# A change to a kernel

A Trainium2 kernel in Tile for eight cores. Each change is traced through the code before it is run; then its result is given, and at the end why.

## The inputs

From the reference program:

~~~python
kernel_name = 'mk_sandwich_d1_jaxref_r4_f5bb2b'
~~~

The reference program's inputs, by name, type and shape, before any split over the cores:

~~~text
L0_attn_x: bfloat16 [8, 512, 256]
L0_attn_Wqk_t: bfloat16 [256, 256]
L0_attn_Wv_t: bfloat16 [256, 256]
L0_attn_Wo_t: bfloat16 [256, 256]
L0_attn_tau_t: bfloat16 [16, 1, 1]
L0_attn_Wqk_c: bfloat16 [256, 256]
L0_attn_Wv_c: bfloat16 [256, 256]
L0_attn_Wo_c: bfloat16 [256, 256]
L0_attn_tau_c: bfloat16 [8, 1, 1]
L0_attn_ln1_w: bfloat16 [256]
L0_attn_ln1_b: bfloat16 [256]
L0_attn_ln2_w: bfloat16 [256]
L0_attn_ln2_b: bfloat16 [256]
L0_attn_gamma1: bfloat16 [256]
L0_attn_gamma2: bfloat16 [256]
L0_ffn_w_router: bfloat16 [256, 8]
L0_ffn_w1: bfloat16 [8, 256, 1024]
L0_ffn_b1: bfloat16 [8, 1024]
L0_ffn_w2: bfloat16 [8, 1024, 256]
L0_ffn_b2: bfloat16 [8, 256]
~~~

## The kernel

This version passes the check below.

~~~python
import concourse.bass as bass
from concourse import mybir
from concourse.libnrt import TRN2_NUM_CORES_PER_NODE as NODE
from concourse.libnrt import PhysicalAddress, get_dma_mask_from_physical, logical_to_physical_core_id
BF = mybir.dt.bfloat16
F = mybir.dt.float32
U32 = mybir.dt.uint32
I16 = mybir.dt.int16
I32 = mybir.dt.int32
ET = mybir.EngineType
A = mybir.AluOpType
AF = mybir.ActivationFunctionType
X = mybir.AxisListType.X
EPS = 1e-5
NSB = 8
WHY = "counts of this core's 512 tokens, bounded by construction"
def phys(logical, node):
    return logical_to_physical_core_id(logical, node, trn_type="TRN2")
def mask(src, dst, node):
    return get_dma_mask_from_physical(phys(src, node), phys(dst, node))
def input_shard_spec():
    return {"L0_attn_x": (("core_a", "core_b", "hbm"), None, None)}
def kernel(tc, ins, outs):
    nc = tc.nc
    def behind(inst, prev):
        tc.add_manual_dep(inst.ins, prev.ins.name, mybir.DependencyInfo(mybir.DependencyClass.NoSync, mybir.DependencyReason.DATA))
    with tc.tile_pool(name="cp", bufs=1) as cp, tc.tile_pool(name="sp", bufs=2) as sp:
        ap_cm = tc.tile_pool(name="ap", bufs=2)
        wp = ap_cm.__enter__()
        pp_cm = tc.tile_pool(name="pp", bufs=1, space=bass.MemoryType.PSUM)
        pp = pp_cm.__enter__()
        n_ps = [0]
        def big(dt=F):
            n_ps[0] += 1
            return pp.tile([128, 1024 if dt == F else 2048], dt, name=f"big{n_ps[0]}", tag="big", bufs=3)
        def sm(dt=F):
            n_ps[0] += 1
            return pp.tile([128, 512 if dt == F else 1024], dt, name=f"sm{n_ps[0]}", tag="sm", bufs=2)
        nc.scalar.preload_act_table_set("natural_log_exp_and_others")
        x = cp.tile([128, 4, 256], BF, name="x")
        nc.sync.dma_start(out=x[:], in_=ins["L0_attn_x"][0].rearrange("(t p) d -> p t d", p=128))
        rows = cp.tile([88, 128], BF, name="rows")
        tau_b = cp.tile([128, 16], BF, name="tau_b")
        nc.sync.dma_start(out=tau_b[:], in_=ins["L0_attn_tau_t"].rearrange("h a b -> (a b h)").partition_broadcast(128))
        for i, n in enumerate(["L0_attn_ln1_w", "L0_attn_ln1_b", "L0_attn_ln2_w", "L0_attn_ln2_b"]):
            nc.sync.dma_start(out=rows[64 + 2 * i : 66 + 2 * i, :], in_=ins[n].rearrange("(k p) -> k p", p=128))
        nc.sync.dma_start(out=rows[0:64, :], in_=ins["L0_ffn_b1"].rearrange("e (m p) -> (e m) p", p=128))
        nc.sync.dma_start(out=rows[72:88, :], in_=ins["L0_ffn_b2"].rearrange("e (k p) -> (e k) p", p=128))
        def loadw(name, dst):
            nc.sync.dma_start(out=dst, in_=ins[name].rearrange("(k p) e -> p k e", p=128))
        wt = wp.tile([128, 2, 512], BF, name="wt", bufs=1)
        loadw("L0_attn_Wqk_t", wt[:, :, 0:256])
        loadw("L0_attn_Wv_t", wt[:, :, 256:512])
        wo_t = wp.tile([128, 2, 264], BF, name="wo_t", bufs=1)
        loadw("L0_attn_Wo_t", wo_t[:, :, 0:256])
        gam = wp.tile([128, 2, 256], BF, name="gam", bufs=1)
        nc.sync.dma_start(out=gam[:, 0, :], in_=ins["L0_attn_gamma1"][:].partition_broadcast(128))
        nc.sync.dma_start(out=gam[:, 1, :], in_=ins["L0_attn_gamma2"][:].partition_broadcast(128))
        wqk_c = wp.tile([128, 2, 256], BF, name="wqk_c", bufs=1)
        loadw("L0_attn_Wqk_c", wqk_c[:])
        wv_c = wp.tile([128, 2, 256], BF, name="wv_c", bufs=1)
        loadw("L0_attn_Wv_c", wv_c[:])
        wo_c = wp.tile([128, 2, 264], BF, name="wo_c", bufs=1)
        loadw("L0_attn_Wo_c", wo_c[:, :, 0:256])
        tauc_b = cp.tile([128, 8], BF, name="tauc_b")
        nc.sync.dma_start(out=tauc_b[:], in_=ins["L0_attn_tau_c"].rearrange("h a b -> (a b h)").partition_broadcast(128))
        wr = cp.tile([128, 2, 8], BF, name="wr")
        loadw("L0_ffn_w_router", wr[:])
        w1 = cp.tile([128, 8, 2, 1024], BF, name="w1")
        w2 = cp.tile([128, 8, 8, 256], BF, name="w2")
        for e in range(8):
            nc.sync.dma_start(out=w1[:, e, :, :], in_=ins["L0_ffn_w1"][e].rearrange("(k p) h -> p k h", p=128))
            nc.sync.dma_start(out=w2[:, e, :, :], in_=ins["L0_ffn_w2"][e].rearrange("(k p) h -> p k h", p=128))
        ident = cp.tile([128, 128], BF, name="ident")
        nc.gpsimd.memset(ident[:], 1.0)
        nc.gpsimd.affine_select(out=ident[:], in_=ident[:], compare_op=A.is_equal, fill=0.0, base=0,
                                pattern=[[-1, 128]], channel_multiplier=1)
        epst = cp.tile([128, 1], F, name="epst")
        nc.gpsimd.memset(epst[:], EPS)
        qA = wp.tile([128, 4, 16, 32], BF, name="qA", bufs=1)
        qB = wp.tile([128, 4, 16, 32], BF, name="qB", bufs=1)
        nc.gpsimd.memset(qA[:, :, :, 16:32], 0.0)
        nc.gpsimd.memset(qA[:, :, :, 19:22], 1.0)
        nc.gpsimd.memset(qB[:, :, :, 16:32], 0.0)
        nc.gpsimd.memset(qB[:, :, :, 16:19], 1.0)
        V = wp.tile([128, 4, 16, 17], BF, name="V", bufs=1)
        nc.gpsimd.memset(V[:, :, :, 16:17], 1.0)
        onesF = wp.tile([128, 128], F, name="onesF", bufs=1)
        nc.gpsimd.memset(onesF[:], 1.0)
        cmask = wp.tile([128, 128], F, name="cmask", bufs=1)
        nc.gpsimd.memset(cmask[:], -1e30)
        for hh in range(4):
            nc.gpsimd.memset(cmask[32 * hh : 32 * hh + 32, 32 * hh : 32 * hh + 32], 0.0)
        iota8 = cp.tile([128, 4, 8], F, name="iota8")
        for e in range(8):
            nc.gpsimd.memset(iota8[:, :, e : e + 1], float(e))
        utri = cp.tile([128, 128], BF, name="utri")
        nc.gpsimd.memset(utri[:], 1.0)
        nc.gpsimd.affine_select(out=utri[:], in_=utri[:], compare_op=A.is_gt, fill=0.0, base=0,
                                pattern=[[1, 128]], channel_multiplier=-1)
        onesB = cp.tile([128, 128], BF, name="onesB")
        nc.gpsimd.memset(onesB[:], 1.0)
        iota1 = cp.tile([128, 512], I16, name="iota1")
        nc.gpsimd.iota(iota1[:], pattern=[[1, 512]], base=0, channel_multiplier=0)
        every = cp.tile([128, 4, 8, 256], BF, name="every")
        xg = cp.tile([128, 2, 2, 1024], BF, name="xg")
        yeb = [cp.tile([128, 2, 1024], BF, name=f"ye{i}") for i in range(2)]
        def stats(src, name):
            mv = cp.tile([128, 4, 2], F, name="mv" + name)
            for t in range(4):
                st = sp.tile([128, 6], F, name="st", tag="st", bufs=4)
                nc.vector.bn_stats(out=st[:], in_=src(t))
                nc.vector.bn_aggr(out=mv[:, t, :], in_=st[:])
            return mv
        def rstd(var, name):
            r = cp.tile([128, 4, 1], F, name="r" + name)
            nc.scalar.activation(r[:], var, AF.Ln, bias=epst[:])
            nc.scalar.activation(r[:], r[:], AF.Exp, scale=-0.5)
            return r
        mv0 = stats(lambda t: x[:, t, :], "0")
        r0 = rstd(mv0[:, :, 1:2], "0")
        var1 = cp.tile([128, 4, 1], F, name="var1")
        nc.vector.tensor_tensor(out=var1[:], in0=mv0[:, :, 1:2], in1=r0[:], op=A.mult)
        nc.vector.tensor_tensor(out=var1[:], in0=var1[:], in1=r0[:], op=A.mult)
        r1 = rstd(var1[:], "1")
        nc.vector.tensor_tensor(out=r1[:], in0=r1[:], in1=r0[:], op=A.mult)
        st16 = cp.tile([128, 16], F, name="st16")
        nc.vector.tensor_scalar(out=st16[:], in0=tau_b[:], scalar1=-0.25, scalar2=1e-30, op0=A.mult, op1=A.max)
        nc.vector.scalar_tensor_tensor(out=st16[:], in0=tau_b[:], scalar=0.25, in1=st16[:], op0=A.mult, op1=A.max)
        nc.scalar.activation(st16[:], st16[:], AF.Ln)
        nc.scalar.activation(st16[:], st16[:], AF.Exp, scale=0.5)
        for k in range(2):
            wv_ = wt[:, k, 0:256].rearrange("p (h d) -> p h d", d=16)
            nc.vector.tensor_tensor(out=wv_, in0=wv_, in1=st16[:].unsqueeze(2).to_broadcast([128, 16, 16]), op=A.mult)
        for k in range(2):
            nc.gpsimd.tensor_tensor(out=wo_t[:, k, 0:256], in0=wo_t[:, k, 0:256], in1=gam[:, 0, :], op=A.mult)
            nc.gpsimd.tensor_tensor(out=wo_c[:, k, 0:256], in0=wo_c[:, k, 0:256], in1=gam[:, 1, :], op=A.mult)
        vec = cp.tile([128, 88], F, name="vec")
        vps = sm(BF)
        nc.tensor.transpose(vps[:, 0:88], rows[:], ident[0:88, 0:88])
        nc.vector.tensor_copy(out=vec[:], in_=vps[:, 0:88])
        xh = wp.tile([128, 4, 256], BF, name="xh", bufs=1)
        for t in range(4):
            nc.vector.tensor_scalar(out=xh[:, t, :], in0=x[:, t, :], scalar1=mv0[:, t, 0:1], scalar2=r1[:, t, :],
                                    op0=A.subtract, op1=A.mult)
        def ln_transpose(src, iw, ib, name):
            lnT = wp.tile([128, 2, 512], BF, name=name, bufs=1)
            for k in range(2):
                ps = sm(BF)
                for t in range(4):
                    nc.tensor.transpose(ps[:, t * 128 : t * 128 + 128], src[:, t, k * 128 : k * 128 + 128], ident[:])
                if iw is None:
                    nc.vector.tensor_copy(out=lnT[:, k, :], in_=ps[:, 0:512])
                else:
                    nc.vector.tensor_scalar(out=lnT[:, k, :], in0=ps[:, 0:512], scalar1=vec[:, iw + k : iw + k + 1],
                                            scalar2=vec[:, ib + k : ib + k + 1], op0=A.mult, op1=A.add)
            return lnT
        lnT = ln_transpose(xh, 64, 66, "lnT")
        q2 = cp.tile([128, 4, 16], F, name="q2")
        for t in range(4):
            ps = sm()
            for k in range(2):
                nc.tensor.matmul(ps[:], lhsT=lnT[:, k, t * 128 : t * 128 + 128], rhs=wt[:, k, :], start=k == 0, stop=k == 1)
            qs = ps[:, 0:256].rearrange("p (h d) -> p h d", d=16)
            nc.scalar.copy(out=qA[:, t, :, 0:16], in_=qs)
            nc.scalar.copy(out=qB[:, t, :, 0:16], in_=qs)
            nc.vector.tensor_copy(out=V[:, t, :, 0:16], in_=ps[:, 256:512].rearrange("p (h d) -> p h d", d=16))
            sq = wp.tile([128, 16, 16], F, name="sq", tag="sq")
            nc.vector.tensor_tensor(out=sq[:], in0=qA[:, t, :, 0:16], in1=qA[:, t, :, 0:16], op=A.mult)
            nc.vector.reduce_sum(out=q2[:, t, :], in_=sq[:], axis=X)
        rem = cp.tile([128, 4, 16], F, name="rem")
        nc.vector.tensor_scalar(out=q2[:], in0=q2[:], scalar1=-0.5, scalar2=None, op0=A.mult)
        nc.vector.tensor_copy(out=qA[:, :, :, 16:17].rearrange("p t h o -> p t (h o)"), in_=q2[:])
        nc.vector.tensor_tensor(out=rem[:], in0=q2[:], in1=qA[:, :, :, 16:17].rearrange("p t h o -> p t (h o)"), op=A.subtract)
        nc.vector.tensor_copy(out=qA[:, :, :, 17:18].rearrange("p t h o -> p t (h o)"), in_=rem[:])
        nc.vector.tensor_tensor(out=rem[:], in0=rem[:], in1=qA[:, :, :, 17:18].rearrange("p t h o -> p t (h o)"), op=A.subtract)
        nc.vector.tensor_copy(out=qA[:, :, :, 18:19].rearrange("p t h o -> p t (h o)"), in_=rem[:])
        nc.vector.tensor_copy(out=qB[:, :, :, 19:22].rearrange("p t h o -> p (t h) o"),
                              in_=qA[:, :, :, 16:19].rearrange("p t h o -> p (t h) o"))
        aT = wp.tile([128, 4, 512], BF, name="aT", bufs=1)
        bT = wp.tile([128, 4, 512], BF, name="bT", bufs=1)
        for gp in range(2):
            for src, dst in ((qA, aT), (qB, bT)):
                ps = sm(BF)
                for gi in range(2):
                    for t in range(4):
                        nc.tensor.transpose(
                            ps[:, gi * 512 + t * 128 : gi * 512 + t * 128 + 128],
                            src[:, t, (2 * gp + gi) * 4 : (2 * gp + gi) * 4 + 4, :].rearrange("p h d -> p (h d)"), ident[:])
                nc.vector.tensor_copy(out=dst[:, 2 * gp : 2 * gp + 2, :].rearrange("p g n -> p (g n)"), in_=ps[:])
        y0h = wp.tile([128, 4, 256], BF, name="y0h", bufs=1)
        y0l = wp.tile([128, 4, 256], BF, name="y0l", bufs=1)
        Xc = cp.tile([128, 4, 8], F, name="Xc")
        XR = cp.tile([128, 4, 8], F, name="XR")
        csb = cp.tile([128, 8], F, name="csb")
        tauc = cp.tile([128, 2], F, name="tauc")
        def side():
            y0 = wp.tile([128, 4, 256], F, name="y0", bufs=1)
            for t in range(4):
                nc.vector.tensor_scalar(out=y0[:, t, :], in0=x[:, t, :], scalar1=mv0[:, t, 0:1], scalar2=r0[:, t, :],
                                        op0=A.subtract, op1=A.mult)
                nc.gpsimd.tensor_copy(out=y0h[:, t, :], in_=y0[:, t, :])
                nc.gpsimd.tensor_tensor(out=y0l[:, t, :], in0=y0[:, t, :], in1=y0h[:, t, :], op=A.subtract)
            nc.gpsimd.memset(xg[:, :, :, 512:1024], 0.0)
            for i in range(2):
                nc.gpsimd.memset(yeb[i][:], 0.0)
            for hh in range(4):
                nc.vector.tensor_scalar(out=tauc[32 * hh : 32 * hh + 32, :], in0=tauc_b[32 * hh : 32 * hh + 32, hh:8:4],
                                        scalar1=2.0 * 512.0 ** -0.5, scalar2=None, op0=A.mult)
            xT = ln_transpose(x, None, None, "xT")
            ps = sm()
            for t in range(4):
                for k in range(2):
                    nc.tensor.matmul(ps[:, t * 8 : t * 8 + 8], lhsT=xT[:, k, t * 128 : t * 128 + 128], rhs=wr[:, k, :],
                                     start=k == 0, stop=k == 1)
            for k in range(2):
                nc.tensor.matmul(ps[:, 32:40], lhsT=onesB[:], rhs=wr[:, k, :], start=k == 0, stop=k == 1)
            nc.vector.tensor_copy(out=csb[:], in_=ps[:, 32:40])
            for t in range(4):
                nc.vector.tensor_scalar(out=XR[:, t, :], in0=csb[:], scalar1=mv0[:, t, 0:1], scalar2=None, op0=A.mult)
            nc.vector.tensor_tensor(out=Xc[:].rearrange("p t e -> p (t e)"), in0=ps[:, 0:32],
                                    in1=XR[:].rearrange("p t e -> p (t e)"), op=A.subtract)
            nc.vector.tensor_tensor(out=XR[:], in0=Xc[:], in1=r0[:].to_broadcast([128, 4, 8]), op=A.mult)
            for w in (wo_t, wo_c):
                wT = wp.tile([128, 2, 256], BF, name="wT", tag="wT")
                ps = sm(BF)
                for k in range(2):
                    for j in range(2):
                        nc.tensor.transpose(ps[:, j * 256 + k * 128 : j * 256 + k * 128 + 128], w[:, k, j * 128 : j * 128 + 128], ident[:])
                nc.vector.tensor_copy(out=wT[:].rearrange("p j d -> p (j d)"), in_=ps[:, 0:512])
                ps = sm()
                for k in range(2):
                    for j in range(2):
                        nc.tensor.matmul(ps[:, k * 8 : k * 8 + 8], lhsT=wT[:, j, k * 128 : k * 128 + 128], rhs=wr[:, j, :],
                                         start=j == 0, stop=j == 1)
                nc.vector.tensor_copy(out=w[:, :, 256:264], in_=ps[:, 0:16].rearrange("p (k e) -> p k e", e=8))
        att = wp.tile([128, 4, 256], BF, name="att", bufs=1)
        for g in range(4):
            if g == 1:
                side()
            av = sm()
            avv = av[:, 0:272].rearrange("p (t h d) -> p t h d", t=4, h=4)
            for hp in range(2):
                Es = []
                for jb in range(4):
                    ps = big()
                    for i in range(2):
                        o = 32 * (2 * hp + i)
                        nc.tensor.matmul(ps[:, i * 512 : i * 512 + 512], lhsT=aT[o : o + 32, g, jb * 128 : jb * 128 + 128],
                                         rhs=bT[o : o + 32, g, :], start=True, stop=True)
                    E = wp.tile([128, 2, 512], BF, name="E", tag="E", bufs=10)
                    nc.scalar.activation(E[:].rearrange("p a n -> p (a n)"), ps[:], AF.Exp, scale=2.0)
                    Es.append(E)
                for i in range(2):
                    for ib in range(4):
                        for jb in range(4):
                            nc.tensor.matmul(avv[:, ib, 2 * hp + i, :], lhsT=Es[jb][:, i, ib * 128 : ib * 128 + 128],
                                             rhs=V[:, jb, 4 * g + 2 * hp + i, :], start=jb == 0, stop=jb == 3)
            rc = wp.tile([128, 4, 4, 1], F, name="rc", tag="rc")
            nc.vector.reciprocal(out=rc[:], in_=avv[:, :, :, 16:17])
            nc.vector.tensor_tensor(out=att[:, :, g * 64 : g * 64 + 64].rearrange("p t (h d) -> p t h d", h=4),
                                    in0=avv[:, :, :, 0:16], in1=rc[:].to_broadcast([128, 4, 4, 16]), op=A.mult)
        def lntiles(name):
            return (cp.tile([128, 4, 2], F, name="mv" + name), cp.tile([128, 4, 1], F, name="r" + name),
                    cp.tile([128, 4, 1], F, name="nm" + name))
        def bn(src, mv, t):
            st = sp.tile([128, 6], F, name="st", tag="st", bufs=4)
            nc.vector.bn_stats(out=st[:], in_=src)
            nc.vector.bn_aggr(out=mv[:, t, :], in_=st[:])
        def rs(h, r, var, scale=1.0):
            hs = slice(2 * h, 2 * h + 2)
            nc.scalar.activation(r[:, hs, :], var[:, hs, :], AF.Ln, bias=epst[:], scale=scale)
            nc.scalar.activation(r[:, hs, :], r[:, hs, :], AF.Exp, scale=-0.5)
        def neg(h, nmr, mean, r):
            hs = slice(2 * h, 2 * h + 2)
            nc.vector.scalar_tensor_tensor(out=nmr[:, hs, :], in0=mean[:, hs, :], scalar=-1.0, in1=r[:, hs, :], op0=A.mult, op1=A.mult)
        Yb = [big(), big()]
        def Yv(t, n=256):
            return Yb[t // 2][:, (t % 2) * 512 : (t % 2) * 512 + n]
        gb = big()
        def warm(n, cols=512):
            for _ in range(n):
                nc.tensor.matmul(gb[:, 512 : 512 + cols], lhsT=ident[:], rhs=wt[:, 0, 0:cols], start=True, stop=True, skip_group_check=True)
        attT = wp.tile([128, 2, 512], BF, name="attT", bufs=1)
        lcT = wp.tile([128, 2, 512], BF, name="lcT", bufs=1)
        qc = wp.tile([128, 4, 256], BF, name="qc", bufs=1)
        GI = wp.tile([128, 2, 128], F, name="GI", bufs=1)
        vT = wp.tile([128, 2, 512], BF, name="vT", bufs=1)
        L = wp.tile([128, 2, 128], F, name="L", bufs=1)
        nmx = cp.tile([128, 2], F, name="nmx")
        Pc = wp.tile([128, 2, 128], BF, name="Pc", bufs=1)
        den = cp.tile([128, 2], F, name="den")
        PW = wp.tile([128, 2, 264], BF, name="PW", bufs=1)
        mv2, r2, nm2 = lntiles("2")
        mv3, r3, nm3 = lntiles("3")
        _, r4, nm4 = lntiles("4")
        lgs = wp.tile([128, 4, 8], F, name="lgs", bufs=1)
        mc = wp.tile([128, 4, 8], F, name="mc", bufs=1)
        mx = cp.tile([128, 4, 8], F, name="mx")
        mi = cp.tile([128, 4, 8], U32, name="mi")
        x1 = cp.tile([128, 4, 256], F, name="x1")
        zh = cp.tile([128, 4, 256], BF, name="zh")
        ss = cp.tile([128, 4, 2, 2, 8], BF, name="ss")
        sf = cp.tile([128, 4, 2, 8], F, name="sf")
        mif = cp.tile([128, 4, 2], F, name="mif")
        nmc = cp.tile([128, 4, 1], F, name="nmc")
        v4 = cp.tile([128, 4, 1], F, name="v4")
        pr = cp.tile([128, 4, 8], F, name="pr")
        ps_ = cp.tile([128, 4, 1], F, name="ps_")
        gw = cp.tile([128, 4, 2], F, name="gw")
        cnti = cp.tile([1, 32], I32, name="cnti")
        cntf = cp.tile([1, 32], F, name="cntf")
        gg = cp.tile([128, 4, 2], F, name="gg")
        sq = ss[:].rearrange("p t a j e -> p t a (j e)")
        def tsl(t):
            return slice(t * 128, t * 128 + 128)
        for k in range(2):
            ps = sm(BF)
            for t in range(4):
                nc.tensor.transpose(ps[:, tsl(t)], att[:, t, k * 128 : k * 128 + 128], ident[:])
            nc.vector.tensor_copy(out=attT[:, k, 0:256], in_=ps[:, 0:256])
            nc.scalar.copy(out=attT[:, k, 256:512], in_=ps[:, 256:512])
            if k == 0:
                for t in range(4):
                    nc.tensor.matmul(Yv(t), lhsT=ident[:], rhs=y0h[:, t, :], start=True, stop=False, skip_group_check=True)
                    nc.tensor.matmul(Yv(t), lhsT=ident[:], rhs=y0l[:, t, :], start=False, stop=False, skip_group_check=True)
                    nc.tensor.matmul(Yv(t, 264), lhsT=attT[:, 0, tsl(t)], rhs=wo_t[:, 0, :], start=False, stop=False, skip_group_check=True)
        ALL = {ET.PE, ET.DVE, ET.Activation}
        with tc.manual_schedule(engines=ALL):
            for t in range(4):
                nc.tensor.matmul(Yv(t, 264), lhsT=attT[:, 1, tsl(t)], rhs=wo_t[:, 1, :], start=False, stop=True, skip_group_check=True)
            warm(4)
            bn(Yv(0), mv2, 0)
            bn(Yv(1), mv2, 1)
            rs(0, r2, mv2[:, :, 1:2])
            bn(Yv(2), mv2, 2)
            neg(0, nm2, mv2[:, :, 0:1], r2)
            bn(Yv(3), mv2, 3)
            tpp = [sm(BF), sm(BF)]
            def norm2(t):
                if t % 2 == 0:
                    nc.vector.tensor_scalar(out=xh[:, t, :], in0=Yv(t), scalar1=mv2[:, t, 0:1], scalar2=r2[:, t, :],
                                            op0=A.subtract, op1=A.mult)
                else:
                    nc.scalar.activation(xh[:, t, :], Yv(t), AF.Identity, scale=r2[:, t, :], bias=nm2[:, t, :])
                for k in range(2):
                    o = k * 256 + t % 2 * 128
                    nc.tensor.transpose(tpp[t // 2][:, o : o + 128], xh[:, t, k * 128 : k * 128 + 128], ident[:])
            def evac2(h):
                nc.vector.tensor_scalar(out=lcT[:, 0, h * 256 : h * 256 + 256], in0=tpp[h][:, 0:256], scalar1=vec[:, 68:69],
                                        scalar2=vec[:, 70:71], op0=A.mult, op1=A.add)
                nc.scalar.activation(lcT[:, 1, h * 256 : h * 256 + 256], tpp[h][:, 256:512], AF.Identity, scale=vec[:, 69:70],
                                     bias=vec[:, 71:72])
            def qk2(h):
                qps = sm()
                for i in range(2):
                    for k in range(2):
                        nc.tensor.matmul(qps[:, i * 256 : i * 256 + 256], lhsT=lcT[:, k, tsl(2 * h + i)], rhs=wqk_c[:, k, :],
                                         start=k == 0, stop=k == 1)
                nc.vector.tensor_copy(out=qc[:, 2 * h, :], in_=qps[:, 0:256])
                nc.scalar.copy(out=qc[:, 2 * h + 1, :], in_=qps[:, 256:512])
            norm2(0)
            norm2(1)
            rs(1, r2, mv2[:, :, 1:2])
            neg(1, nm2, mv2[:, :, 0:1], r2)
            norm2(2)
            norm2(3)
            evac2(0)
            evac2(1)
            qk2(0)
            qk2(1)
            gps = gb[:, 0:256]
            for t in range(4):
                for m in range(2):
                    nc.tensor.matmul(gps[:, tsl(m)], lhsT=qc[:, t, tsl(m)], rhs=qc[:, t, tsl(m)], start=t == 0 and m == 0, stop=t == 3,
                                     skip_group_check=True)
            nc.vector.scalar_tensor_tensor(out=GI[:], in0=gps.rearrange("p (m c) -> p m c", m=2), scalar=-0.5,
                                           in1=ident[:].unsqueeze(1).to_broadcast([128, 2, 128]), op0=A.mult, op1=A.mult)
            vps = [sm(), sm()]
            for m in range(2):
                for k in range(2):
                    nc.tensor.matmul(vps[m][:], lhsT=wv_c[:, k, tsl(m)], rhs=lcT[:, k, :], start=k == 0, stop=k == 1)
                nc.scalar.copy(out=vT[:, m, :], in_=vps[m][:])
                if m == 0:
                    nc.tensor.matmul(gps, lhsT=onesF[:], rhs=GI[:].rearrange("p m c -> p (m c)"), start=False, stop=True,
                                     skip_group_check=True)
            warm(3)
            for m in range(2):
                nc.vector.scalar_tensor_tensor(out=L[:, m, :], in0=gps[:, tsl(m)], scalar=tauc[:, m : m + 1], in1=cmask[:],
                                               op0=A.mult, op1=A.add)
                nc.vector.tensor_reduce(out=nmx[:, m : m + 1], in_=L[:, m, :], axis=X, op=A.max, negate=True)
                nc.scalar.activation(Pc[:, m, :], L[:, m, :], AF.Exp, bias=nmx[:, m : m + 1], accum_out=den[:, m : m + 1])
            for m in range(2):
                nc.vector.reciprocal(out=den[:, m : m + 1], in_=den[:, m : m + 1])
                nc.vector.tensor_scalar(out=Pc[:, m, :], in0=Pc[:, m, :], scalar1=den[:, m : m + 1], scalar2=None, op0=A.mult)
                ps = sm()
                nc.tensor.matmul(ps[:, 0:264], lhsT=Pc[:, m, :], rhs=wo_c[:, m, :], start=True, stop=True)
                if m == 0:
                    nc.scalar.copy(out=PW[:, m, :], in_=ps[:, 0:264])
                else:
                    nc.vector.tensor_copy(out=PW[:, m, 0:128], in_=ps[:, 0:128])
                    nc.scalar.copy(out=PW[:, m, 128:264], in_=ps[:, 128:264])
            for m in range(2):
                for t in range(4):
                    nc.tensor.matmul(Yv(t, 264), lhsT=vT[:, m, tsl(t)], rhs=PW[:, m, :], start=False, stop=m == 1, skip_group_check=True)
            warm(7)
            for t in range(4):
                bn(Yv(t), mv3, t)
                if t % 2 == 1:
                    rs(t // 2, r3, mv3[:, :, 1:2])
            nc.vector.tensor_tensor(out=mc[:], in0=mv3[:, :, 0:1].to_broadcast([128, 4, 8]),
                                    in1=csb[:].unsqueeze(1).to_broadcast([128, 4, 8]), op=A.mult)
            nc.vector.tensor_tensor(out=mc[:], in0=XR[:], in1=mc[:], op=A.subtract)
            for h in range(2):
                hs = slice(2 * h, 2 * h + 2)
                ext = Yb[h][:].rearrange("p (t n) -> p t n", t=2)[:, :, 256:264]
                nc.vector.tensor_tensor(out=mc[:, hs, :], in0=ext, in1=mc[:, hs, :], op=A.add)
            nc.vector.tensor_tensor(out=mc[:], in0=mc[:], in1=r3[:].to_broadcast([128, 4, 8]), op=A.mult)
            nc.vector.tensor_tensor(out=lgs[:], in0=mc[:], in1=Xc[:], op=A.add)
            for t in range(4):
                nc.vector.max(out=mx[:, t, :], in_=lgs[:, t, :])
            for t in range(4):
                nc.vector.max_index(out=mi[:, t, :], in_max=mx[:, t, :], in_values=lgs[:, t, :])
            nc.vector.tensor_copy(out=mif[:], in_=mi[:, :, 0:2])
            ib = mif[:].unsqueeze(3).to_broadcast([128, 4, 2, 8])
            iota8b = iota8[:].unsqueeze(2).to_broadcast([128, 4, 2, 8])
            nc.vector.tensor_tensor(out=ss[:, :, 0, :, :], in0=iota8b, in1=ib, op=A.is_equal)
            nc.vector.tensor_tensor(out=ss[:, :, 1, :, :], in0=iota8b, in1=ib, op=A.is_gt)
            pos = sm()
            pv = pos[:, 0:64].rearrange("p (t a) -> p t a", t=4)
            nc.tensor.matmul(pv, lhsT=utri[:], rhs=sq[:, :, 0, :], start=True, stop=False, skip_group_check=True)
            for i in range(1, 4):
                nc.tensor.matmul(pv[:, i:4, :], lhsT=onesB[:], rhs=sq[:, 0 : 4 - i, 0, :], start=False, stop=False, skip_group_check=True)
            for i in range(4):
                nc.tensor.matmul(pv, lhsT=onesB[:], rhs=sq[:, i, 1, :].unsqueeze(1).to_broadcast([128, 4, 16]), start=False, stop=i == 3,
                                 skip_group_check=True)
            pos2 = sm()
            for i in range(4):
                nc.tensor.matmul(pos2[:, 0:32], lhsT=onesB[:], rhs=ss[:, i].rearrange("p a j e -> p (a j e)"), start=i == 0, stop=i == 3)
            warm(4)
            neg_all = nc.vector.scalar_tensor_tensor(out=nm3[:], in0=mv3[:, :, 0:1], scalar=-1.0, in1=r3[:], op0=A.mult, op1=A.mult)
            nc.vector.tensor_tensor(out=nmc[:], in0=nm3[:], in1=mv0[:, :, 0:1], op=A.subtract)
            sqd = wp.tile([128, 256], F, name="sqd", bufs=1)
            def x1u(t):
                nc.vector.scalar_tensor_tensor(out=x1[:, t, :], in0=Yv(t), scalar=r3[:, t, :], in1=x[:, t, :], op0=A.mult, op1=A.add)
                nc.scalar.activation(sqd[:], x1[:, t, :], AF.Square, bias=nmc[:, t, :], accum_out=v4[:, t, :])
            def zh_(t, act):
                if act:
                    nc.scalar.activation(zh[:, t, :], x1[:, t, :], AF.Identity, scale=r4[:, t, :], bias=nm4[:, t, :])
                else:
                    nc.vector.tensor_scalar(out=zh[:, t, :], in0=x1[:, t, :], scalar1=r4[:, t, :], scalar2=nm4[:, t, :],
                                            op0=A.mult, op1=A.add)
            def nm4_(h):
                hs = slice(2 * h, 2 * h + 2)
                nc.vector.tensor_tensor(out=nm4[:, hs, :], in0=nmc[:, hs, :], in1=r4[:, hs, :], op=A.mult)
            x1u(0)
            x1u(1)
            rs(0, r4, v4, 1.0 / 256)
            nc.vector.tensor_tensor(out=sf[:].rearrange("p t j e -> p t (j e)"), in0=pv, in1=sq[:, :, 0, :], op=A.mult)
            nc.vector.reduce_sum(out=gg[:], in_=sf[:], axis=X)
            P = cp.tile([128, 2, 4, 512], BF, name="P", bufs=1)
            def P_(j, t):
                nc.vector.tensor_scalar(out=P[:, j, t, :], in0=iota1[:], scalar1=gg[:, t, j : j + 1], scalar2=None, op0=A.is_equal)
            x1u(2)
            x1u(3)
            rs(1, r4, v4, 1.0 / 256)
            nm4_(0)
            zh_(0, True)
            P_(0, 0)
            P_(0, 1)
            nm4_(1)
            zh_(1, True)
            zh_(2, False)
            P_(0, 2)
            zh_(3, True)
            P_(0, 3)
            nc.vector.tensor_copy(out=cntf[:], in_=pos2[0:1, 0:32])
            nc.vector.tensor_tensor(out=cnti[:, 8:16], in0=cntf[:, 0:8], in1=cntf[:, 8:16], op=A.add)
            nc.vector.tensor_scalar(out=cnti[:, 8:16], in0=cnti[:, 8:16], scalar1=1.0, scalar2=None, op0=A.max)
            nc.vector.tensor_copy(out=cnti[:, 0:8], in_=cntf[:, 0:8])
            nc.vector.tensor_copy(out=cnti[:, 16:32], in_=cntf[:, 16:32])
            P_(1, 0)
            P_(1, 1)
            nc.vector.tensor_tensor(out=pr[:], in0=mx[:], in1=mx[:, :, 0:1].to_broadcast([128, 4, 8]), op=A.subtract)
            nc.vector.tensor_tensor(out=pr[:], in0=pr[:], in1=r4[:].to_broadcast([128, 4, 8]), op=A.mult)
            last_exp = nc.scalar.activation(pr[:], pr[:], AF.Exp)
            nc.scalar.preload_act_table_set("gelu_apprx_tanh_and_others")
            P_(1, 2)
            P_(1, 3)
        pp_cm.__exit__(None, None, None)
        ap_cm.__exit__(None, None, None)
        ap_cm = tc.tile_pool(name="fw", bufs=2, reuse_waits="tile")
        wp = ap_cm.__enter__()
        pp_cm = tc.tile_pool(name="fp", bufs=1, space=bass.MemoryType.PSUM, reuse_waits="tile")
        fp = pp_cm.__enter__()
        def ft(tag, bufs, dt=F):
            n_ps[0] += 1
            return fp.tile([128, 512 if dt == F else 1024], dt, name=f"f{n_ps[0]}", tag=tag, bufs=bufs)
        def regs(lo, engines, mn, mx_):
            return nc.values_load_multi_w_load_instructions(cnti[0:1, lo : lo + 8], engines=engines, min_val=mn, max_val=mx_,
                                                            skip_runtime_bounds_check_because=WHY)[1]
        Pw = wp.tile([128, 2, 4, 512], BF, name="Pw", bufs=1)
        with tc.manual_schedule(engines=ALL):
            cT_ = regs(8, [ET.PE, ET.Activation, ET.DVE], 1, 512)
            cA = regs(0, [ET.DVE], 0, 512)
            sA = regs(16, [ET.DVE], 0, 512)
            sB = regs(24, [ET.DVE], 0, 512)
            shp = {}
            for key, eng in (("pe", nc.tensor), ("act", nc.scalar), ("dve", nc.vector)):
                shp[key] = [eng.shape_register(e) for e in range(8)]
                for e0 in range(0, 8, 4):
                    eng.move_shape(shp[key][e0 : e0 + 4], [[(1, cT_[e])] for e in range(e0, e0 + 4)])
            gx = [ft("h", 4) for _ in range(4)]
            for j in range(2):
                for t in range(4):
                    for k in range(2):
                        nc.tensor.matmul(gx[2 * j + k][:], lhsT=zh[:, t, k * 128 : k * 128 + 128], rhs=P[:, j, t, :], start=t == 0, stop=t == 3)
                if j == 0:
                    nc.scalar.copy(out=xg[:, 1, 0, 0:512], in_=gx[1][:])
                    nc.vector.tensor_copy(out=xg[:, 0, 0, 0:512], in_=gx[0][:])
                else:
                    for k in range(2):
                        nc.scalar.copy(out=xg[:, k, 1, 256:512], in_=gx[2 + k][:, 256:512])
                        nc.vector.tensor_copy(out=xg[:, k, 1, 0:256], in_=gx[2 + k][:, 0:256])
            nc.vector.reduce_sum(out=ps_[:], in_=pr[:], axis=X)
            nc.vector.reciprocal(out=ps_[:], in_=ps_[:])
            nc.vector.tensor_tensor(out=gw[:], in0=pr[:, :, 0:2], in1=ps_[:].to_broadcast([128, 4, 2]), op=A.mult)
        for t in range(4):
            nc.gpsimd.tensor_scalar(out=x1[:, t, :], in0=x1[:, t, :], scalar1=nm3[:, t, :], scalar2=None, op0=A.add)
        for j in range(2):
            for t in range(4):
                nc.gpsimd.tensor_scalar(out=Pw[:, j, t, :], in0=iota1[:], scalar1=gg[:, t, j : j + 1], scalar2=gw[:, t, j : j + 1],
                                        op0=A.is_equal, op1=A.mult)
        PT = wp.tile([128, NSB, 512], BF, name="PTs", bufs=1)
        yS = wp.tile([128, 2, 2, 1024], BF, name="yS", bufs=1)
        xes, hTs, ypss = {}, {}, {}
        def take(e):
            xes[e] = wp.tile([128, 2, 1024], BF, name="xe", tag="xe", bufs=3)
            nc.vector.tensor_copy(out=xes[e][:, :, 0:512], in_=xg[:, :, 0, bass.ds(sA[e], 512)])
            nc.vector.tensor_copy(out=xes[e][:, :, bass.ds(cA[e], 512)], in_=xg[:, :, 1, bass.ds(sB[e], 512)])
        def ffn1(e, m):
            if m == 0:
                hTs[e] = wp.tile([128, 8, 512], BF, name="hT", tag="hT", bufs=2)
            pe, ac = shp["pe"][e], shp["act"][e]
            ps = ft("h", 4)
            for k in range(2):
                nc.tensor.matmul(ps[:].shape_from_register(pe), lhsT=w1[:, e, k, m * 128 : m * 128 + 128],
                                 rhs=xes[e][:, k, 0:512].shape_from_register(pe), start=k == 0, stop=k == 1)
            return nc.scalar.activation(hTs[e][:, m, :].shape_from_register(ac), ps[:].shape_from_register(ac), AF.Gelu_apprx_tanh,
                                        bias=vec[:, e * 8 + m : e * 8 + m + 1])
        def ffn2(e, k, ms):
            if 0 in ms:
                ypss[e, k] = ft("y", 2)
            yps, pe, dv = ypss[e, k], shp["pe"][e], shp["dve"][e]
            for m in ms:
                nc.tensor.matmul(yps[:].shape_from_register(pe), lhsT=w2[:, e, m, k * 128 : k * 128 + 128],
                                 rhs=hTs[e][:, m, :].shape_from_register(pe), start=m == 0, stop=m == 7)
            if 7 in ms:
                nc.vector.tensor_scalar(out=yeb[e % 2][:, k, 0:512].shape_from_register(dv), in0=yps[:].shape_from_register(dv),
                                        scalar1=vec[:, 72 + e * 2 + k : 73 + e * 2 + k], scalar2=None, op0=A.add)
        def give(e, k0, k1):
            nc.vector.tensor_copy(out=yS[:, k0:k1, 0, bass.ds(sA[e], 512)], in_=yeb[e % 2][:, k0:k1, 0:512])
            nc.vector.tensor_copy(out=yS[:, k0:k1, 1, bass.ds(sB[e], 512)], in_=yeb[e % 2][:, k0:k1, bass.ds(cA[e], 512)])
        def pt(sb):
            tp = ft("t", 2, BF)
            for i in range(4):
                nc.tensor.transpose(tp[:, i * 128 : i * 128 + 128], Pw[:, sb // 4, i, sb % 4 * 128 : sb % 4 * 128 + 128], ident[:])
            nc.vector.tensor_copy(out=PT[:, sb, :], in_=tp[:, 0:512])
        ysb = wp.tile([128, NSB, 256], BF, name="ysb", bufs=1)
        mv5, r5, nm5 = lntiles("5")
        mine = wp.tile([128, 4, 256], BF, name="mine", bufs=1)
        f5 = wp.tile([128, 4, 256], F, name="f5", bufs=1)
        with tc.manual_schedule(engines={ET.PE, ET.DVE}):
            take(0)
            take(1)
            for m in range(8):
                ffn1(0, m)
            for e in range(8):
                for s in range(8):
                    if e < 7:
                        last_gelu = ffn1(e + 1, s)
                    ffn2(e, s // 4, range(s % 4 * 2, s % 4 * 2 + 2))
                    if e == 7 and s == 3:
                        give(7, 0, 1)
                    if s == 3 and e < 6:
                        take(e + 2)
                give(e, 0 if e < 7 else 1, 2)
                if 3 <= e <= 6:
                    pt(2 * (e - 3))
                    pt(2 * (e - 3) + 1)
            lnexp = nc.scalar.preload_act_table_set("natural_log_exp_and_others")
            behind(lnexp, last_gelu)
            tps = [ft("h", 4, BF) for _ in range(4)]
            for k in range(2):
                for sb in range(NSB):
                    o = sb % 2 * 256 + k * 128
                    nc.tensor.transpose(tps[sb // 2][:, o : o + 128], yS[:, k, sb // 4, sb % 4 * 128 : sb % 4 * 128 + 128], ident[:])
            for q in range(4):
                dst = ysb[:, 2 * q : 2 * q + 2, :].rearrange("p s c -> p (s c)")
                if q % 2 == 0:
                    nc.vector.tensor_copy(out=dst, in_=tps[q][:, 0:512])
                else:
                    nc.scalar.copy(out=dst, in_=tps[q][:, 0:512])
            opss = []
            for t in range(4):
                ops = ft("y" if t < 2 else "t", 2)
                opss.append(ops)
                for sb in range(NSB):
                    nc.tensor.matmul(ops[:, 0:256], lhsT=PT[:, sb, t * 128 : t * 128 + 128], rhs=ysb[:, sb, :],
                                     start=sb == 0, stop=sb == NSB - 1)
            def st5(t):
                st = sp.tile([128, 6], F, name="st", tag="st", bufs=4)
                nc.vector.bn_stats(out=st[:], in_=opss[t][:, 0:256])
                nc.vector.bn_aggr(out=mv5[:, t, :], in_=st[:])
                behind(nc.scalar.activation(r5[:, t, :], mv5[:, t, 1:2], AF.Ln, bias=epst[:]), lnexp)
                nc.scalar.activation(r5[:, t, :], r5[:, t, :], AF.Exp, scale=-0.5)
            def nrm5(t):
                nc.vector.scalar_tensor_tensor(out=nm5[:, t, :], in0=mv5[:, t, 0:1], scalar=-1.0, in1=r5[:, t, :], op0=A.mult, op1=A.mult)
                nc.scalar.activation(f5[:, t, :], opss[t][:, 0:256], AF.Identity, scale=r5[:, t, :], bias=nm5[:, t, :])
            def add5(t):
                nc.vector.tensor_tensor(out=mine[:, t, :], in0=f5[:, t, :], in1=x1[:, t, :], op=A.add)
            st5(0)
            nrm5(0)
            st5(1)
            add5(0)
            nrm5(1)
            st5(2)
            add5(1)
            nrm5(2)
            st5(3)
            add5(2)
            nc.vector.tensor_scalar(out=f5[:, 3, :], in0=opss[3][:, 0:256], scalar1=mv5[:, 3, 0:1], scalar2=None, op0=A.subtract)
            nc.vector.scalar_tensor_tensor(out=mine[:, 3, :], in0=f5[:, 3, :], scalar=r5[:, 3, :], in1=x1[:, 3, :], op0=A.mult, op1=A.add)
        with tc.collective(replica_groups=[list(range(8))], shared_outs=[every[:]], sems=4) as cc:
            for arm in tc.SwitchCoreId([ET.Pool, ET.SP], n=2 * NODE):
                core, node = arm.logical % 8, arm.node_id_4
                base = arm.logical - core
                dst = PhysicalAddress.from_phys(phys(base, node))
                for t in range(4):
                    cc.remote_dma(every[:, t, core, :], mine[:, t, :], remote_sem=cc.sems[t], pid=dst.pnc, routing_id=dst.rid,
                                  dma_engine_mask=mask(base + core, base, node))
                    if core == 0:
                        cc.wait_inc(cc.sems[t], sum(mask(base + c, base, node).bit_count() for c in range(8)), acquire=[every[:, t]])
                        nc.sync.dma_start(out=outs[0][:, t * 128 : t * 128 + 128, :].rearrange("r p d -> p r d"), in_=every[:, t])
        pp_cm.__exit__(None, None, None)
        ap_cm.__exit__(None, None, None)
~~~

## The check

Each version is built for the chip and then run in the instruction-level simulator with its race detector on. The run must end, and the outputs must be finite and agree with the reference within bounds. A version can fail by a data race, a semaphore race, a deadlock, NaN or inf, wrong values, a read of memory that it has not written, or a refusal by the build. The simulator fills memory that was never written with NaN and refuses most reads of bytes that still belong to an earlier tile. Tile gives a tile its slot at its first write; tiles of one tag take their slots in the order in which the code first writes them, while other ready work may be reordered; a deadlock over slots is found when the kernel is built.

## Change 1, to the kernel above

~~~diff
--- before.py
+++ after.py
@@ -329,7 +329,7 @@
         with tc.manual_schedule(engines=ALL):
             for t in range(4):
                 nc.tensor.matmul(Yv(t, 264), lhsT=attT[:, 1, tsl(t)], rhs=wo_t[:, 1, :], start=False, stop=True, skip_group_check=True)
-            warm(4)
+            warm(6)
             bn(Yv(0), mv2, 0)
             bn(Yv(1), mv2, 1)
             rs(0, r2, mv2[:, :, 1:2])
@@ -361,10 +361,12 @@
                 nc.scalar.copy(out=qc[:, 2 * h + 1, :], in_=qps[:, 256:512])
             norm2(0)
             norm2(1)
+            warm(3)
             rs(1, r2, mv2[:, :, 1:2])
             neg(1, nm2, mv2[:, :, 0:1], r2)
             norm2(2)
             norm2(3)
+            warm(1)
             evac2(0)
             evac2(1)
             qk2(0)
@@ -384,7 +386,7 @@
                 if m == 0:
                     nc.tensor.matmul(gps, lhsT=onesF[:], rhs=GI[:].rearrange("p m c -> p (m c)"), start=False, stop=True,
                                      skip_group_check=True)
-            warm(3)
+            warm(6)
             for m in range(2):
                 nc.vector.scalar_tensor_tensor(out=L[:, m, :], in0=gps[:, tsl(m)], scalar=tauc[:, m : m + 1], in1=cmask[:],
                                                op0=A.mult, op1=A.add)
@@ -400,14 +402,37 @@
                 else:
                     nc.vector.tensor_copy(out=PW[:, m, 0:128], in_=ps[:, 0:128])
                     nc.scalar.copy(out=PW[:, m, 128:264], in_=ps[:, 128:264])
+            warm(1)
             for m in range(2):
                 for t in range(4):
                     nc.tensor.matmul(Yv(t, 264), lhsT=vT[:, m, tsl(t)], rhs=PW[:, m, :], start=False, stop=m == 1, skip_group_check=True)
-            warm(7)
-            for t in range(4):
-                bn(Yv(t), mv3, t)
-                if t % 2 == 1:
-                    rs(t // 2, r3, mv3[:, :, 1:2])
+            warm(9)
+            sqd = wp.tile([128, 256], F, name="sqd", bufs=1)
+            def x1u(t):
+                nc.vector.scalar_tensor_tensor(out=x1[:, t, :], in0=Yv(t), scalar=r3[:, t, :], in1=x[:, t, :], op0=A.mult, op1=A.add)
+            def sq4(t):
+                nc.scalar.activation(sqd[:], x1[:, t, :], AF.Square, bias=nmc[:, t, :], accum_out=v4[:, t, :])
+            def zh_(t):
+                nc.scalar.activation(zh[:, t, :], x1[:, t, :], AF.Identity, scale=r4[:, t, :], bias=nm4[:, t, :])
+            def half4(h):
+                hs = slice(2 * h, 2 * h + 2)
+                neg(h, nm3, mv3[:, :, 0:1], r3)
+                nc.vector.tensor_tensor(out=nmc[:, hs, :], in0=nm3[:, hs, :], in1=mv0[:, hs, 0:1], op=A.subtract)
+            def nm4_(h):
+                hs = slice(2 * h, 2 * h + 2)
+                nc.vector.tensor_tensor(out=nm4[:, hs, :], in0=nmc[:, hs, :], in1=r4[:, hs, :], op=A.mult)
+            bn(Yv(0), mv3, 0)
+            bn(Yv(1), mv3, 1)
+            rs(0, r3, mv3[:, :, 1:2])
+            bn(Yv(2), mv3, 2)
+            half4(0)
+            bn(Yv(3), mv3, 3)
+            rs(1, r3, mv3[:, :, 1:2])
+            x1u(0)
+            x1u(1)
+            sq4(0)
+            sq4(1)
+            rs(0, r4, v4, 1.0 / 256)
             nc.vector.tensor_tensor(out=mc[:], in0=mv3[:, :, 0:1].to_broadcast([128, 4, 8]),
                                     in1=csb[:].unsqueeze(1).to_broadcast([128, 4, 8]), op=A.mult)
             nc.vector.tensor_tensor(out=mc[:], in0=XR[:], in1=mc[:], op=A.subtract)
@@ -417,10 +442,15 @@
                 nc.vector.tensor_tensor(out=mc[:, hs, :], in0=ext, in1=mc[:, hs, :], op=A.add)
             nc.vector.tensor_tensor(out=mc[:], in0=mc[:], in1=r3[:].to_broadcast([128, 4, 8]), op=A.mult)
             nc.vector.tensor_tensor(out=lgs[:], in0=mc[:], in1=Xc[:], op=A.add)
+            half4(1)
             for t in range(4):
                 nc.vector.max(out=mx[:, t, :], in_=lgs[:, t, :])
             for t in range(4):
                 nc.vector.max_index(out=mi[:, t, :], in_max=mx[:, t, :], in_values=lgs[:, t, :])
+            nm4_(0)
+            zh_(0)
+            zh_(1)
+            x1u(2)
             nc.vector.tensor_copy(out=mif[:], in_=mi[:, :, 0:2])
             ib = mif[:].unsqueeze(3).to_broadcast([128, 4, 2, 8])
             iota8b = iota8[:].unsqueeze(2).to_broadcast([128, 4, 2, 8])
@@ -438,55 +468,31 @@
             for i in range(4):
                 nc.tensor.matmul(pos2[:, 0:32], lhsT=onesB[:], rhs=ss[:, i].rearrange("p a j e -> p (a j e)"), start=i == 0, stop=i == 3)
             warm(4)
-            neg_all = nc.vector.scalar_tensor_tensor(out=nm3[:], in0=mv3[:, :, 0:1], scalar=-1.0, in1=r3[:], op0=A.mult, op1=A.mult)
-            nc.vector.tensor_tensor(out=nmc[:], in0=nm3[:], in1=mv0[:, :, 0:1], op=A.subtract)
-            sqd = wp.tile([128, 256], F, name="sqd", bufs=1)
-            def x1u(t):
-                nc.vector.scalar_tensor_tensor(out=x1[:, t, :], in0=Yv(t), scalar=r3[:, t, :], in1=x[:, t, :], op0=A.mult, op1=A.add)
-                nc.scalar.activation(sqd[:], x1[:, t, :], AF.Square, bias=nmc[:, t, :], accum_out=v4[:, t, :])
-            def zh_(t, act):
-                if act:
-                    nc.scalar.activation(zh[:, t, :], x1[:, t, :], AF.Identity, scale=r4[:, t, :], bias=nm4[:, t, :])
-                else:
-                    nc.vector.tensor_scalar(out=zh[:, t, :], in0=x1[:, t, :], scalar1=r4[:, t, :], scalar2=nm4[:, t, :],
-                                            op0=A.mult, op1=A.add)
-            def nm4_(h):
-                hs = slice(2 * h, 2 * h + 2)
-                nc.vector.tensor_tensor(out=nm4[:, hs, :], in0=nmc[:, hs, :], in1=r4[:, hs, :], op=A.mult)
-            x1u(0)
-            x1u(1)
-            rs(0, r4, v4, 1.0 / 256)
+            x1u(3)
+            sq4(2)
+            sq4(3)
+            rs(1, r4, v4, 1.0 / 256)
             nc.vector.tensor_tensor(out=sf[:].rearrange("p t j e -> p t (j e)"), in0=pv, in1=sq[:, :, 0, :], op=A.mult)
             nc.vector.reduce_sum(out=gg[:], in_=sf[:], axis=X)
             P = cp.tile([128, 2, 4, 512], BF, name="P", bufs=1)
             def P_(j, t):
                 nc.vector.tensor_scalar(out=P[:, j, t, :], in0=iota1[:], scalar1=gg[:, t, j : j + 1], scalar2=None, op0=A.is_equal)
-            x1u(2)
-            x1u(3)
-            rs(1, r4, v4, 1.0 / 256)
-            nm4_(0)
-            zh_(0, True)
-            P_(0, 0)
-            P_(0, 1)
+            for t in range(4):
+                P_(0, t)
             nm4_(1)
-            zh_(1, True)
-            zh_(2, False)
-            P_(0, 2)
-            zh_(3, True)
-            P_(0, 3)
+            zh_(2)
+            zh_(3)
             nc.vector.tensor_copy(out=cntf[:], in_=pos2[0:1, 0:32])
             nc.vector.tensor_tensor(out=cnti[:, 8:16], in0=cntf[:, 0:8], in1=cntf[:, 8:16], op=A.add)
             nc.vector.tensor_scalar(out=cnti[:, 8:16], in0=cnti[:, 8:16], scalar1=1.0, scalar2=None, op0=A.max)
             nc.vector.tensor_copy(out=cnti[:, 0:8], in_=cntf[:, 0:8])
             nc.vector.tensor_copy(out=cnti[:, 16:32], in_=cntf[:, 16:32])
-            P_(1, 0)
-            P_(1, 1)
+            for t in range(4):
+                P_(1, t)
             nc.vector.tensor_tensor(out=pr[:], in0=mx[:], in1=mx[:, :, 0:1].to_broadcast([128, 4, 8]), op=A.subtract)
             nc.vector.tensor_tensor(out=pr[:], in0=pr[:], in1=r4[:].to_broadcast([128, 4, 8]), op=A.mult)
             last_exp = nc.scalar.activation(pr[:], pr[:], AF.Exp)
             nc.scalar.preload_act_table_set("gelu_apprx_tanh_and_others")
-            P_(1, 2)
-            P_(1, 3)
         pp_cm.__exit__(None, None, None)
         ap_cm.__exit__(None, None, None)
         ap_cm = tc.tile_pool(name="fw", bufs=2, reuse_waits="tile")
@@ -522,15 +528,6 @@
                     for k in range(2):
                         nc.scalar.copy(out=xg[:, k, 1, 256:512], in_=gx[2 + k][:, 256:512])
                         nc.vector.tensor_copy(out=xg[:, k, 1, 0:256], in_=gx[2 + k][:, 0:256])
-            nc.vector.reduce_sum(out=ps_[:], in_=pr[:], axis=X)
-            nc.vector.reciprocal(out=ps_[:], in_=ps_[:])
-            nc.vector.tensor_tensor(out=gw[:], in0=pr[:, :, 0:2], in1=ps_[:].to_broadcast([128, 4, 2]), op=A.mult)
-        for t in range(4):
-            nc.gpsimd.tensor_scalar(out=x1[:, t, :], in0=x1[:, t, :], scalar1=nm3[:, t, :], scalar2=None, op0=A.add)
-        for j in range(2):
-            for t in range(4):
-                nc.gpsimd.tensor_scalar(out=Pw[:, j, t, :], in0=iota1[:], scalar1=gg[:, t, j : j + 1], scalar2=gw[:, t, j : j + 1],
-                                        op0=A.is_equal, op1=A.mult)
         PT = wp.tile([128, NSB, 512], BF, name="PTs", bufs=1)
         yS = wp.tile([128, 2, 2, 1024], BF, name="yS", bufs=1)
         xes, hTs, ypss = {}, {}, {}
@@ -572,7 +569,16 @@
         f5 = wp.tile([128, 4, 256], F, name="f5", bufs=1)
         with tc.manual_schedule(engines={ET.PE, ET.DVE}):
             take(0)
+            nc.vector.reduce_sum(out=ps_[:], in_=pr[:], axis=X)
+            nc.vector.reciprocal(out=ps_[:], in_=ps_[:])
+            nc.vector.tensor_tensor(out=gw[:], in0=pr[:, :, 0:2], in1=ps_[:].to_broadcast([128, 4, 2]), op=A.mult)
             take(1)
+            for j in range(2):
+                for t in range(4):
+                    nc.gpsimd.tensor_scalar(out=Pw[:, j, t, :], in0=iota1[:], scalar1=gg[:, t, j : j + 1], scalar2=gw[:, t, j : j + 1],
+                                            op0=A.is_equal, op1=A.mult)
+            for t in range(4):
+                nc.gpsimd.tensor_scalar(out=x1[:, t, :], in0=x1[:, t, :], scalar1=nm3[:, t, :], scalar2=None, op0=A.add)
             for m in range(8):
                 ffn1(0, m)
             for e in range(8):
~~~

### Trace

**Step 1. Hunks, in order.**
1. `warm(4)` becomes `warm(6)`: PE writes to `gb[:, 512:1024]`.
2. `warm(3)` is added after `norm2(1)` and `warm(1)` after `norm2(3)`: same bank.
3. `warm(3)` becomes `warm(6)`, before the `L` loop.
4. `warm(1)` precedes the `vT`/`PW` matmuls, `warm(7)` becomes `warm(9)`, the helpers move up, and the mv3/r3 part is re-ordered per half. Buffers: `x1`, `nm3`, `nmc`, `v4`, `r4`, `sqd`.
5. `half4(1)` is placed before the max loop; `nm4_(0)`, `zh_(0)`, `zh_(1)`, `x1u(2)` after `max_index`.
6. The old block goes; `x1u(3)`, `sq4(2)`, `sq4(3)`, `rs(1, r4, ...)` come after `warm(4)`; the `P_` loops and `zh_` calls are re-ordered, all `zh` on ScalarE.
7. The `ps_`/`gw` block and the Pool loops leave their place after the gather.
8. They come back around `take(1)`, under `manual_schedule(engines={ET.PE, ET.DVE})`, with `Pw` now before the `x1` update.

**Step 2. Extra warm matmuls.** Can they disturb the Gram accumulation in `gb`? A `big` tile is 1024 fp32, so 4096 bytes, two banks. `gps = gb[:, 0:256]` lies in the first; `warm` writes columns 512 to 1023, the second. The Trainium skill's PSUM page says that a first matmul clears written-bits only in the 2 KiB bank of its output. `warm(6)` before the `L` loop runs while VectorE reads `gps[:, tsl(m)]`: different bank, so no collision. The operands `ident` and `wt[:, 0, 0:512]` were both written long before. `wt` belongs to the `ap` pool, which exits after the last warm. No instruction reads the second bank of `gb`.

**Step 3. Slots around the warms.** Does any added warm alter the first-write order of a `big` or `sm` tile? `Yb[0]`, `Yb[1]` are first written before the manual region, and `gb` in the first warm, still after the four `Yv` matmuls. Tag `big` has 3 buffers and `gb` is its last user. The `sm` order stays `tpp` pair, `qps` pair, `vps` pair, two `ps`, `pos`, `pos2`. The warms allocate nothing.

**Step 4. First half of the statistics.** DVE order is bn 0, bn 1, bn 2, `half4(0)`, bn 3, `x1u(0)`, `x1u(1)`. ScalarE order is `rs(0, r3)`, `rs(1, r3)`, `sq4(0)`, `sq4(1)`, `rs(0, r4)`. `half4(0)` calls `neg(0, nm3, mv3[:, :, 0:1], r3)`, reading r3[0:2] and mv3[0:2], both written earlier; `nmc[:, 0:2]` follows from `nm3` and `mv0[:, hs, 0:1]`, shape [128, 2, 1] throughout. `x1u(0)` reads `Yv(0)`, `r3[:, 0]`, `x`. `sq4(0)` reads `nmc[:, 0]`, which `half4(0)` wrote. `rs(0, r4, v4, 1.0 / 256)` reads v4[0:2], written by `sq4(0)` and `sq4(1)`. Each cross-engine edge points back in program order, and Tile puts the semaphores on them.

**Step 5. Can fixed orders on three engines form a cycle?** With every read following its write in the traced text, each engine's next instruction waits only for earlier text. DVE's `half4(0)` waits for ScalarE `rs(0, r3)`, which needs bn 1: earlier. `nm4_(0)` waits for `rs(0, r4)`, which needs `x1u(1)`: earlier. PE's `pos` matmuls wait for `ss`, whose DVE predecessors include `x1u(2)`, which needs `rs(1, r3)`, itself needing bn 3 only. No edge points forward. The slot edge of `pos` is on the two `ps` tiles read into `PW`, also earlier.

**Step 6. Second half.** Is nmc[2:4] written before `sq4(2)`? `half4(1)` stands after the `lgs` add and before the max loop; `sq4(2)` is much later. `x1u(2)` and `x1u(3)` precede `sq4(2)`. `rs(1, r4, ...)` reads v4[2:4], `nm4_(1)` comes after the four `P_(0, t)`, then `zh_(2)`, `zh_(3)`. `zh_` reads `r4[:, t]` and `nm4[:, t]`: for t = 0, 1 from `rs(0, r4)` and `nm4_(0)`, for t = 2, 3 from the second pair. So all four tiles of `zh` exist before the gather matmuls.

**Step 7. Arithmetic.** The old text had `nm3` for all four tiles as -mean·r3 in one instruction; `neg` gives the same by halves. `nmc = nm3 - mean0` is kept, and `nm4 = nmc·r4` too. For t = 2, `zh` moves from `tensor_scalar` to an Identity activation with the same scale and bias. `pr` reads `r4` for all four tiles after both halves. The routing values `mc`, `lgs`, `mx`, `mi` keep their expressions and their r3 inputs, and `rs(1, r3)` precedes the multiply by r3.

**Step 8. `sqd` and overwrites.** `sqd` is written by ScalarE four times and read by nothing; a single buffer in the same pool with the same size. `Yv(t)` is read by `bn`, `ext` and `x1u`, all on DVE, with no PE write to those banks after the `PW` loop. The ScalarE functions used before the gelu load (Ln, Exp, Square, Identity) are those used before in that stretch, and the load still comes after the Exp on `pr`.

**Step 9. Names.** `neg_all` is dropped; no printed line uses it. `zh_` now takes one argument and all four calls give one. `neg`, `rs`, `bn` are defined above the use. `P` is still created before `P_`, whose loops cover j = 0, 1 and t = 0 to 3, eight calls as before.

**Step 10. The moved `gw`.** Is `gw` written before Pool reads it? The three DVE instructions follow `take(0)` and precede the Pool loop in text. `pr`, `ps_`, `gw`, `mx` are `cp` tiles, live throughout. `pr` was finished by ScalarE in the earlier region. The pool exits between touch `ap` and its PSUM pool only. DVE runs `take(0)`, `reduce_sum`, `reciprocal`, multiply, `take(1)`; none depends on a later PE result, since `take` reads `xg`, already evacuated.

**Step 11. Pool work inside the third manual region.** The region fixes PE and DVE only; Pool stays under Tile's scheduling and dependencies. `Pw` is written whole: j = 0, 1 by t = 0 to 3, each [128, 512]. The first read is `pt(0)` at e = 3, transposing `Pw[:, 0, i, 0:128]`; later at e = 6 `pt(7)` reads `Pw[:, 1, i, 384:512]`. Both follow the writes in text, so PE waits on Pool. Pool in turn waits on `gg` and `gw` from DVE instructions before `take(1)`: no loop through PE.

**Step 12. `Pw` memory.** `Pw` is now first written after `xe` of experts 0 and 1. It has its own tag with one buffer, distinct from `xe` and `hT`, so the later first write takes no other tag's slot. Bytes reused from `ap` are guarded by `reuse_waits="tile"` waits on the former tiles, whose last accesses lie before the pool exit. The operands are SBUF only (`iota1`, `gg`, `gw`), legal for Pool, which cannot touch PSUM.

**Step 13. The `x1` update after `Pw`.** The in-place add of `nm3` must follow `sq4` and `zh_` and precede `add5`. The first two are in the earlier region; `add5` and the last `mine` write come after the expert loop. The two Pool loops touch disjoint bytes. `x1` and `nm3` share the same partitions, so no Q7 core reads another core's share.

**Step 14. Weighing.** No fault was found. The riskiest new access is the Pool write of `Pw` from inside the region fixed for PE and DVE; the line `gw` multiply before `take(1)` and the first read `pt(2 * (e - 3))` at e = 3 close it in text order. What remains is the builder's unseen treatment of Pool in that region. The forecast is a pass.

Verdict before the run: it passes the check (chance of passing: 90 in 100).

### Result

The version passed the check.

## Why change 1 passed

A near version read memory that it had not written, or went out of bounds:

~~~text
concourse.bass_interp.WorkerFailure: Worker process crashed during simulation: 1 (exit code 1), 2 (exit code 1), 3 (exit code 1), 4 (exit code 1), 5 (exit code 1), 6 (exit code 1), 7 (exit code 1), 8 (exit code 1)
Worker 1 raised RuntimeError: Attempt to read data for sbuf tensor nm4_875 (id: 118) accessed memory that's uninitialized
(The other workers' errors are in this exception's `raised`, and on stderr.)
~~~

From that version to this one:

~~~diff
--- before.py
+++ after.py
@@ -434,6 +434,4 @@
             sq4(1)
             rs(0, r4, v4, 1.0 / 256)
-            zh_(0)
-            zh_(1)
             nc.vector.tensor_tensor(out=mc[:], in0=mv3[:, :, 0:1].to_broadcast([128, 4, 8]),
                                     in1=csb[:].unsqueeze(1).to_broadcast([128, 4, 8]), op=A.mult)
@@ -451,4 +449,6 @@
                 nc.vector.max_index(out=mi[:, t, :], in_max=mx[:, t, :], in_values=lgs[:, t, :])
             nm4_(0)
+            zh_(0)
+            zh_(1)
             x1u(2)
             nc.vector.tensor_copy(out=mif[:], in_=mi[:, :, 0:2])
@@ -473,6 +473,4 @@
             sq4(3)
             rs(1, r4, v4, 1.0 / 256)
-            zh_(2)
-            zh_(3)
             nc.vector.tensor_tensor(out=sf[:].rearrange("p t j e -> p t (j e)"), in0=pv, in1=sq[:, :, 0, :], op=A.mult)
             nc.vector.reduce_sum(out=gg[:], in_=sf[:], axis=X)
@@ -483,4 +481,6 @@
                 P_(0, t)
             nm4_(1)
+            zh_(2)
+            zh_(3)
             nc.vector.tensor_copy(out=cntf[:], in_=pos2[0:1, 0:32])
             nc.vector.tensor_tensor(out=cnti[:, 8:16], in0=cntf[:, 0:8], in1=cntf[:, 8:16], op=A.add)
~~~

The change splits `nm3` and `nmc` into halves and moves the `nm4_` and `zh_` calls, which already went by halves and tiles; the easiest break is `nm4`. `zh_(t)` reads `bias=nm4[:, t, :]` on ScalarE, while only `nm4_(h)` on VectorE writes that tile. Under `tc.manual_schedule(engines=ALL)` the traced order is the issue order, and Tile derives its waits from earlier accesses, so a read traced before its write gets no wait on it.

In this version `nm4_(0)` stands before `zh_(0)` and `zh_(1)`, and `nm4_(1)` before `zh_(2)` and `zh_(3)`. `nm4_(0)` itself reads `nmc` from `half4(0)` and `r4` from `rs(0, r4, v4, 1.0 / 256)`, both earlier in the text, and the second half has the same chain. All four bias columns therefore exist before they are read.

The near version had `zh_(0)` and `zh_(1)` directly after `rs(0, r4, ...)`, ahead of `nm4_(0)`, and `zh_(2)` and `zh_(3)` directly after `rs(1, r4, ...)`, ahead of `nm4_(1)`. Its run stopped on a read of uninitialized `nm4_875`. The message names the tensor but not the instruction; likely it was `zh_(0)`, the first such read. The rule comes from the code order and the message. What stale SBUF would give on a chip was not run.

The trace in hindsight. Step 6 decided it, placing both `nm4_` calls before their `zh_` reads, though step 14 ranked the `Pw` write as riskiest.

Step 5 is false in "itself needing bn 3 only": `rs(1, r3, ...)` reads `mv3` for t = 2 and 3, so it needs bn 2 and bn 3. It is also loose in "The slot edge of `pos` is on the two `ps` tiles": `pos` takes one `sm` slot and `pos2` the other.

Step 8 is false in "`Yv(t)` is read by `bn`, `ext` and `x1u`, all on DVE": `norm2` reads it too, on ScalarE for t = 1 and 3, before the `PW` matmuls. Its "no PE write to those banks after the `PW` loop" holds only up to the pool exit, since the eight `fp` buffers (4 `h`, 2 `y`, 2 `t`) later take all eight banks. None of these slips alters the outcome.

The pass settles, for the simulator, the doubt left in step 14 about Pool work inside the third manual region.

To carry over. When a fused stage is split into halves and its calls are moved inside a manually scheduled region, check for each moved read, half by half, that the call writing its scale and bias tile stands earlier in the traced text.
